# A change to a kernel

A Trainium2 kernel in raw Bass. Each change is traced through the code before it is run; then its result is given, and at the end why.

## The inputs

The reference program's inputs, by name, type and shape:

~~~text
x: float32 [8, 256, 256]
ctx_1024: float32 [8, 120, 256]
mask_1x1xSxS2_ik0: int32 [1, 1, 256, 120]
L0_xattn_w_q: float32 [256, 256]
L0_xattn_w_k: float32 [256, 256]
L0_xattn_w_v: float32 [256, 256]
L0_xattn_w_o: float32 [256, 256]
L0_ffn_gate_w: float32 [256, 64]
L0_ffn_shared_gate_w: float32 [256, 1]
L0_ffn_shared_gate_up_w: float32 [256, 1024]
L0_ffn_shared_down_w: float32 [512, 256]
L0_ffn_expert_gate_up_w: float32 [64, 256, 256]
L0_ffn_expert_down_w: float32 [64, 128, 256]
L1_xattn_W_q: float32 [256, 256]
L1_xattn_b_q: float32 [256]
L1_xattn_W_k: float32 [256, 256]
L1_xattn_b_k: float32 [256]
L1_xattn_W_v: float32 [256, 256]
L1_xattn_b_v: float32 [256]
L1_xattn_W_o: float32 [256, 256]
L1_xattn_b_o: float32 [256]
L1_ffn_gate_weight: float32 [32, 256]
L1_ffn_gate_bias: float32 [32]
L1_ffn_w_gate: float32 [32, 256, 128]
L1_ffn_w_up: float32 [32, 256, 128]
L1_ffn_w_down: float32 [32, 128, 256]
L1_ffn_shared_w_gate: float32 [256, 128]
L1_ffn_shared_w_up: float32 [256, 128]
L1_ffn_shared_w_down: float32 [128, 256]
L1_ffn_anchor_w_gate: float32 [16, 256, 64]
L1_ffn_anchor_w_up: float32 [16, 256, 64]
L1_ffn_anchor_w_down: float32 [16, 64, 256]
~~~

## The kernel

This version passes the check below. Parts that the changes do not touch are left out, as marked.

~~~python
import numpy as np
import concourse.bass as bass
from concourse import mybir
from contextlib import ExitStack
F32 = mybir.dt.float32
I32 = mybir.dt.int32
U32 = mybir.dt.uint32
ALU = mybir.AluOpType
ACT = mybir.ActivationFunctionType
AX = mybir.AxisListType
P = 128
D = 256
NT = 16
NB = 8
SK = 120
H = 16
ROW = 280
E0 = 64
CAP = 128
R1 = 32
NA = 16
E1 = R1 + NA
T1 = 127
TA = 31
K0 = 8
K1 = 7
NEW = 22
EARLY, BESIDE = 1, 3
FRONT, HELD = 4, 18
NBX = 7
NYT = 6
BIG = 65536.0
SEG = 17
DUM = R1 * SEG
SEG_A = DUM + 1
DUM_A = SEG_A + NA * SEG
BIG1 = 131072.0
OFF = 30000.0
NEG = -3.0e38
EPS = 1e-5
NTL = T1 + TA
AHEAD, EVERY = 48, 4
NU = 2 * NT
LEAD = 9
NR = 33856
# ... lines 46 to 71 left out
def tile_order():
    order, anchors = list(range(AHEAD)), list(range(T1, NTL))
    for i in range(AHEAD, T1):
        order.append(i)
        if (i + 1 - AHEAD) % EVERY == 0:
            order.append(anchors.pop(0))
    return order + anchors
ORDER = tile_order()
ROUTED = ORDER.index(T1 - 1) + 1
FIRST_A = ORDER.index(T1)
def beside(i, late):
    i -= late
    m = i + FRONT if i < 0 else FRONT + i // 3
    if (i >= 0 and i % 3) or not 0 <= m < 12 * (BESIDE - EARLY):
        return None, 0
    g, m = EARLY + m // 12, m % 12
    return (("gate", "up")[m % 2], 4 * g + m // 2) if m < 8 else ("down", 4 * g + m - 8)
class Once:
    def __init__(self, engine, sems):
        self.engine, self.sems, self.had = engine, sems, {}
    def wait_ge(self, name, n):
        if n > self.had.get(name, 0):
            self.engine.wait_ge(self.sems[name], n)
            self.had[name] = n
class Chain:
    def __init__(self, sem):
        self.sem, self.n = sem, 0
    def up(self):
        self.n += 1
        return self.sem, 1
WNAMES = ["wq0", "wk0", "wv0", "wo0", "wq1", "wk1", "wv1", "wo1"]
SIGNALS = (
# ... lines 104 to 118 left out
def build(nc, a, out):
    place = constants()[1]
    ncst = sum(n for _, n in place.values())
    buf0 = nc.dram_tensor("buf0", [E0 * P, ROW], F32)
    buf1 = nc.dram_tensor("buf1", [(DUM_A + 1) * P, ROW], F32)
    yb0 = nc.dram_tensor("yb0", [2048 * K0, D], F32)
    yb1 = nc.dram_tensor("yb1", [2048 * 6, D], F32)
    yba = nc.dram_tensor("yba", [2048, D], F32)
    x_d = a["x"].rearrange("b s d -> (b s) d").rearrange("(n p) d -> p n d", p=P)
    out_d = out.rearrange("b s d -> (b s) d").rearrange("(n p) d -> p n d", p=P)
    with ExitStack() as ctx:
        def sb(name, shape, dt=F32):
            return ctx.enter_context(nc.sbuf_tensor(name, shape, dt))
        PS = ctx.enter_context(nc.psum_tensor("PS", [P, 8, 512], F32))
        C = sb("C", [P, ncst])
        def cst(name):
            o, n = place[name]
            return C[:, o:o + n]
        ident, upper, ones = cst("ident"), cst("upper"), cst("ones")
        X = sb("X", [P, NT, D])
        H2T = sb("H2T", [P, 2, NT * P])
        WS1 = sb("WS1", [P, 768])
        BX = sb("BX", [P, 4, ROW])
        XT = sb("XT", [P, 3, 2, P])
        SL = sb("SL", [P, 2, P])
        AC = sb("AC", [P, 3, P])
        AT = sb("AT", [P, 2, P])
        YT = sb("YT", [P, 3, D])
        DF = sb("DF", [P, 4])
        WC = sb("WC", [P, 8])
        DI = sb("DI", [P, NTL], I32)
        TE = sb("TE", [P, NTL])
        TI = sb("TI", [P, NTL], I32)
        JK = sb("JK", [P, 2, 2, 8])
        SS_ = sb("SS_", [P, 2, 512])
        AS_ = sb("AS_", [P, 4, 512])
        BO = sb("BO", [1, D])
        BQK = sb("BQK", [P, 4])
        GB = sb("GB", [P, R1])
        WR1 = sb("WR1", [P, 2, R1])
        SIG = sb("SIG", [P, NT])
        ST = sb("ST", [P, 4, 2, 6])
        MV = sb("MV", [P, 4, 2, 2])
        NW = sb("NW", [P, 4, 2, 2])
        MX = sb("MX", [P, 3, 8])
        BKM = sb("BKM", [P, 2])
        T2_ = sb("T2_", [P, 4, 64])
        KEY = sb("KEY", [P, 4, 64])
        SUM = sb("SUM", [P, 2, 64])
        M8 = sb("M8", [P, 4, 8])
        G8 = sb("G8", [P, 4, 4, 8])
        GS = sb("GS", [P, 4, 16])
        R8 = sb("R8", [P, 4, 2, 8])
        IX = sb("IX", [P, 4, 8], U32)
# ... lines 173 to 175 left out
        RI = sb("RI", [P, 6, 8], I32)
        K8 = sb("K8", [P, 4, 8])
        Z = sb("Z", [P, ROW])
        TU = sb("TU", [P, NTL], I32)
        PAD = sb("PAD", [P, E1], I32)
        TOT = sb("TOT", [P, E1])
        TIL = sb("TIL", [P, E1])
        CUM = sb("CUM", [P, E1])
        CNT = sb("CNT", [P, 8])
        CMP = sb("CMP", [P, E1])
        CNTG = sb("CNTG", [P, 4, 4])
        R = sb("R", [P, NR])
        at = [0]
        def reg(n):
            at[0] += n
            return R[:, at[0] - n:at[0]]
        CT = reg(1920).rearrange("p (c n) -> p c n", c=2)
        for_l0 = at[0]
        CAPM = reg(2 * SK).rearrange("p (n k) -> p n k", n=2)
        MSK = reg(2 * SK).rearrange("p (n k) -> p n k", n=2).bitcast(I32)
        MF = reg(2 * SK).rearrange("p (n k) -> p n k", n=2)
        LG = reg(256).rearrange("p (s e) -> p s e", s=4)
# ... lines 198 to 200 left out
        YLA = reg(4096)
        KALL = reg(3840).rearrange("p (c b e k) -> p c b e k", c=2, b=NB, e=2)
        AW0R = reg(4 * 512)
        AW0 = AW0R.rearrange("p (w c n) -> p w c n", w=4, c=2)
        YL = [YLA[:, 0:2048], YLA[:, 2048:4096], AW0R]
        lo = at[0]
        HH = reg(2 * 512).rearrange("p (s n d) -> p s n d", s=2, n=2)
        HT = reg(2 * 512).rearrange("p (s c t) -> p s c t", s=2, c=2)
        QT = reg(2 * 512).rearrange("p (s c t) -> p s c t", s=2, c=2)
        VAR = reg(NB * 512)
        VA = VAR.rearrange("p (b g e n) -> p b g e n", b=NB, g=8, e=2)
        VAQ = VAR.rearrange("p (b g q d) -> p b g q d", b=NB, g=8, q=4)
        SM = reg(3 * 960).rearrange("p (s h k) -> p s h k", s=3, h=8)
        PT = reg(4 * 512).rearrange("p (s h t) -> p s h t", s=4, h=4)
        CXT = reg(2 * 256).rearrange("p (s c t) -> p s c t", s=2, c=2)
        RCT = reg(2 * 256).rearrange("p (s n) -> p s n", s=2)
        HR = reg(6 * ROW).rearrange("p (s n) -> p s n", s=6)
        BV = reg(D)
        RP = reg(256).rearrange("p (s e) -> p s e", s=4)
        SEL = reg(256).rearrange("p (s e) -> p s e", s=4)
        EQ = reg(12 * R1).rearrange("p (s n) -> p s n", s=2)
# ... lines 222 to 230 left out
        EWR = [R[:, o:o + 768] for o in ring_at]
        BXS = [BX[:, i, :] for i in range(4)] + [R[:, NR - ROW * i:NR - ROW * i + ROW] for i in (3, 2, 1)]
        YTS = [YT[:, i, :] for i in range(3)] + [AS_[:, 3, 0:D], AS_[:, 3, D:2 * D], AS_[:, 2, D:2 * D]]
# ... lines 234 to 237 left out
        WA = R[:, 24576:28672].rearrange("p (l n) -> p l n", l=NA)
        WD = R[0:64, 28672:32768].rearrange("p (l n) -> p l n", l=NA)
        YF = R[:, 0:NT * 1536].rearrange("p (s n) -> p s n", s=NT)
        YA = R[:, 24576:24576 + NT * D].rearrange("p (s n) -> p s n", s=NT)
        CM3 = SG0R[:, 0:E1 * 16].rearrange("p (e j) -> p e j", j=16)
        PADF = SG0R[:, E1 * 16:E1 * 17]
        sg1 = WS1[:, 0:256].rearrange("p (c n) -> p c n", c=2)
        su1 = WS1[:, 256:512].rearrange("p (c n) -> p c n", c=2)
        sd1 = WS1[:, 512:768]
        yv0 = yb0.rearrange("(t k) d -> t (k d)", k=K0)
        yv1 = yb1.rearrange("(t k) d -> t (k d)", k=6)
        yv1p = yv1.rearrange("(n p) m -> p n m", p=P)
        yva = yba.rearrange("(n p) d -> p n d", p=P)
        buf1t = buf1.rearrange("(u p) r -> u p r", p=P)
        S = {name: ctx.enter_context(nc.semaphore(name)) for name in SIGNALS}
        def chunks(name):
            return a[name].rearrange("(c p) n -> p c n", p=P)
        def aw(l, i):
            return (AW1 if l else AW0)[:, i, :, :]
        def ps_scores(u, half):
            return PS[:, (2 * u + half) % 3, :].rearrange("p (h k) -> p h k", k=P)[:, :, 0:SK]
        spot = {}
        def misc(*key):
            return PS[:, spot[key], 0:256]
        def two(ap):
            return ap.rearrange("p (c t) -> p c t", c=2)
        def mm(e, out_, pairs):
            for i, (left, right) in enumerate(pairs):
                m = e.matmul(out_, left, right, start=(i == 0), stop=(i == len(pairs) - 1))
            return m
        def tr2(e, out_, src):
            e.transpose(out_[:, 0:128], src[:, 0:128], ident)
            return e.transpose(out_[:, 128:256], src[:, 128:256], ident)
        def pause(n):
            for _ in range(n):
                yield
        def step(active):
            for g in list(active):
                if next(g, "end") == "end":
                    active.remove(g)
        def result(i):
            j = i - E0
            s = i % NYT if j < 0 else j % NYT
            return s, i // NYT + 1 if j < 0 else (E0 - s + NYT - 1) // NYT + j // NYT + 1
        def all_back(w, i):
            for k in range(i - NYT + 1, i + 1):
                s, n = result(k)
                w.wait_ge(f"yt{s}", 16 * n)
        def width(i):
            return P if ORDER[i] < T1 else 64
        def scattered(w, l, n):
            if l or n >= 0:
                s = n % 6
                w.wait_ge(f"sc{s}", (n // 6 + 1) * 128 if l == 0 else (3 if s < 4 else 2) * 128 + (n // 6 + 1) * 112)
        def waits_x(w, l, n):
            if l == 0:
                w.wait_ge(f"l_x{n // 4}", 16)
            elif n in (0, 2):
                w.wait_ge("d_xc", n // 2 + 1)
            else:
                w.wait_ge("p_xc", 1 if n == 1 else n - 1)
        def sweep(l, main, prepare, finish, first, behind):
            active = [first] if first is not None else []
            lead = LEAD if l else LEAD - 2
            for u in range(-lead if l else 4 - lead, NU + 1):
                if (u + lead) % 4 == 0 and (u + lead) // 4 < NB:
                    active.append(prepare((u + lead) // 4))
                for slot in range(6):
                    main(u, slot)
                    if slot == 4 and u % 2 and 0 <= u - 2:
                        active.append(finish((u - 2) // 2, active))
                    elif u == NU and slot == 5:
                        active.append(finish(NT - 1, active))
                    step(active)
                    if u >= NU - 5 and (slot % 2 or u == NU):
                        step(active)
            active.extend(behind)
            while active:
                step(active)
        block = ctx.enter_context(nc.Block())
        @block.tensor
        def _(e):
            w = Once(e, S)
            def attention(l, behind, ready):
                wq, wk, wv, wo = (aw(l, i) for i in range(4))
                turns = [5, 7]
                reader = {}
                def bank(*key, sem, n):
                    b = turns.pop(0)
                    turns.append(b)
                    if b in reader:
                        w.wait_ge(*reader[b])
                    reader[b] = (sem, n)
                    spot[(l,) + key] = b
                    return PS[:, b, 0:256]
                w.wait_ge(f"l_{WNAMES[4 * l + 1]}", 16)
                w.wait_ge("l_ct", 16)
                if l:
# ... lines 336 to 338 left out
                    w.wait_ge("d_add", 16)
                    w.wait_ge("d_ps", 16)
                    w.wait_ge("d_lg", 16)
                def keys_out(c):
                    for half in range(2):
                        mm(e, PS[:, 2 * c + half, 0:480],
                           [(wk[:, k, c * P:c * P + P], CT[:, k, half * 480:half * 480 + 480]) for k in range(2)]).then_inc(
                               S["s_kt"], 1)
                def values_out(b):
                    w.wait_ge(f"l_{WNAMES[4 * l + 2]}", 16)
                    m = bank("v", b, sem="d_v", n=8 * l + b + 1)
                    mm(e, m[0:SK, :], [(CT[:, k, b * SK:b * SK + SK], wv[:, k, :]) for k in range(2)]).then_inc(S["s_v"], 1)
                def rows_in(b, i):
                    w.wait_ge("l_c", 16)
                    w.wait_ge("d_h", 16 * l + 2 * b + i + 1)
                    tr2(e, bank("ht", 2 * b + i, sem="a_ht", n=16 * l + 2 * b + i + 1), HH[:, b % 2, i, :]).then_inc(S["s_tr"], 1)
                def queries(b, c):
                    w.wait_ge(f"l_{WNAMES[4 * l]}", 16)
                    w.wait_ge("a_ht", 16 * l + 2 * b + 2)
                    m = bank("q", b, c, sem="a_q", n=16 * l + 2 * b + c + 1)
                    mm(e, m, [(wq[:, k, c * P:c * P + P], HT[:, b % 2, k, :]) for k in range(2)]).then_inc(S["s_q"], 1)
                def prepare(b):
                    yield from pause(13)
                    for i in range(2):
                        rows_in(b, i)
                        yield from pause(4)
                    yield from pause(4)
                    for c in range(2):
                        queries(b, c)
                        yield from pause(4)
                    if l == 0 and b + 1 < NB:
                        values_out(b + 1)
                def scores(u):
                    n, b, s = u // 2, u // 4, (u // 4) % 2
                    w.wait_ge("a_q", 16 * l + 2 * b + 2)
                    w.wait_ge("a_kt", 4 * l + 4)
                    w.wait_ge("d_kt", 4 * l + 4)
                    if u > 1:
                        w.wait_ge("a_ex" if l else "d_cap", 64 * l + 2 * u - 1)
                    elif u:
                        w.wait_ge("a_ex" if l else "d_cap", 64 * l + 1)
                    for c in range(2):
                        for half in range(2):
                            r = slice(32 * (2 * (u % 2) + half), 32 * (2 * (u % 2) + half) + 32)
                            x = e.matmul(ps_scores(u, half)[:, 2 * c:2 * c + 2, :], QT[r, s, c, (n % 2) * P:(n % 2) * P + P],
                                         KALL[r, c, b, :, :], start=True, stop=True)
                            if c:
                                x.then_inc(S["s_s"], 1)
                def turn(u, half):
                    z = u % 3
                    w.wait_ge("a_ex", 64 * l + 2 * u + half + 1)
                    if u:
                        if l == 0:
                            w.wait_ge("a_pt", 2 * (u - 1) + half + 1)
                        elif half == 0:
                            w.wait_ge("a_pt", 64 + u)
                        else:
                            w.wait_ge("d_pt", u)
                    for i in range(4):
                        x = e.transpose(PS[0:SK, 3 + half, i * P:i * P + P], SM[:, z, 4 * half + i, :], ident)
                    x.then_inc(S["s_t"], 1)
                def values(u):
# ... lines 401 to 410 left out
                    for what in range(2):
                        for side in range(2):
                            for half in range(2):
                                r = 2 * (u % 2) + half
                                for c in range(2):
                                    q = (r + 2 * c) % 4
                                    left = VA[0:SK, b, 4 * c + r, side, :] if what == 0 else \
                                        cst("pair")[0:SK, 32 * side:32 * side + 32]
                                    x = e.matmul(PS[32 * q:32 * q + 32, 6, 256 * what + P * c:256 * what + P * c + P], left,
                                                 PT[0:SK, 2 * (u % 2) + half, 2 * c + side, :],
                                                 start=(side == 0), stop=(side == 1))
                    x.then_inc(S["s_o"], 1)
                def finish(n, active):
# ... lines 424 to 428 left out
                    if l:
                        w.wait_ge("l_small", 128)
                        pairs.append((ones[0:1, :], BO[0:1, :]))
                    mm(e, bank("wo", n, sem="d_x", n=16 * l + n + 1), pairs).then_inc(S["s_wo"], 1)
                    yield from pause(11)
# ... lines 434 to 437 left out
                    if l == 0:
                        w.wait_ge("l_wr0", 16)
                        m = bank("rt", n, sem="d_lg", n=n + 1)
                        mm(e, m[:, 0:65], [(H2T[:, i, n * P:n * P + P], WR0[:, i, :]) for i in range(2)]).then_inc(S["s_rt"], 1)
                        yield from pause(6)
# ... lines 443 to 453 left out
                    else:
                        w.wait_ge("p_set", 1)
                    m = bank("ps", n, sem="d_ps", n=16 * l + n + 1)
                    mm(e, m[:, 0:wd], [(upper, SEL[:, s, 0:wd]), (ones, SUM[:, k, 0:wd])]).then_inc(S["s_ps"], 1)
                    done.add(n)
# ... lines 459 to 477 left out
                            scores(u + 1)
                done = set()
                if l == 0:
                    keys_out(0)
                    for i in range(2):
                        rows_in(0, i)
                    keys_out(1)
                    for c in range(2):
                        queries(0, c)
                    scores(0)
                    values_out(0)
                    values_out(1)
                else:
                    for c in range(2):
                        keys_out(c)
                    for b in range(NB):
                        values_out(b)
                def tables():
                    while NT - 1 not in done:
                        yield
                    w.wait_ge("d_sum", 33)
                    m = bank("tot", sem="d_tot", n=1)
                    mm(e, m[:, 0:E1], [(ones, SUM[:, 0, 0:E1])]).then_inc(S["s_tot"], 1)
                    yield from pause(10)
                    w.wait_ge("d_cnt", 4)
# ... lines 503 to 510 left out
            def shared(l, nchunk, gate, up, down, ready, groups):
                k = nchunk * groups[0]
                for g in groups:
# ... lines 514 to 517 left out
                    if l == 0:
                        w.wait_ge("l_s0", 32 if g < EARLY else 64)
                        w.wait_ge("d_cap", 64)
                        w.wait_ge("a_pt", 64)
                    else:
                        w.wait_ge("l_small", 128)
                        w.wait_ge("a_ex", 128)
                        w.wait_ge("a_pt", 96)
                        w.wait_ge("d_pt", 32)
                    w.wait_ge("d_cx", 16 * l + 16)
                    z0 = k
                    for i in range(nchunk):
                        ws = k % 2
                        if k > 1:
                            w.wait_ge("d_as", 16 * l + k - 1)
                        mm(e, PS[:, 2 * ws, :], [(gate(c, i), rhs[c]) for c in range(2)])
                        mm(e, PS[:, 2 * ws + 1, :], [(up(c, i), rhs[c]) for c in range(2)]).then_inc(S["s_gu"], 1)
                        k += 1
                        yield from pause(6)
                    for j in range(4):
                        n, bk = 4 * g + j, (4, 6)[j % 2]
                        w.wait_ge("d_as", 16 * l + k)
                        if n > 1:
                            w.wait_ge("d_add", 16 * l + n - 1)
                        mm(e, PS[:, bk, 0:256],
                           [(AS_[:, (z0 + i) % 4, j * P:j * P + P], down(i)) for i in range(nchunk)]).then_inc(S["s_dn"], 1)
# ... lines 544 to 548 left out
            def turn_rows(i):
                j = i if i < E0 else i - E0
                w.wait_ge(f"bx{i % NBX}", 16 * (i // NBX + 1))
                if j > 1:
                    w.wait_ge("d_xt", i - 1)
                tr2(e, PS[:, j % 2, 0:256], BXS[i % NBX][:, 0:D]).then_inc(S["s_ta"], 1)
            w.wait_ge("d_as", 4 * EARLY)
            w.wait_ge("d_add", 4 * EARLY)
            w.wait_ge("d_lg", 16)
            w.wait_ge("d_ps", 16)
            def shared_step(what, k):
                if what == "down":
# ... lines 561 to 564 left out
                    mm(e, PS[:, 6 + j % 2, 0:256],
                       [(AS_[:, i, j * P:j * P + P], SD0L[:, i, :]) for i in range(4)]).then_inc(S["s_dn"], 1)
                    return
                g, i = k // 4, k % 4
                rhs = [H2T[:, c, g * 512:g * 512 + 512] for c in range(2)]
# ... lines 570 to 610 left out
            def shared_behind():
                def half(g, weights):
                    w.wait_ge("l_small", 128)
                    w.wait_ge("a_h2t", 16 + 4 * g + 4)
                    w.wait_ge("a_ex", 128)
                    w.wait_ge("a_pt", 96)
                    w.wait_ge("d_pt", 32)
                    if g > 1:
                        w.wait_ge("d_as", 16 + g - 1)
                    return mm(e, PS[:, 2 * (g % 2) + (weights is su1), :],
                              [(weights[:, c, :], H2T[:, c, g * 512:g * 512 + 512]) for c in range(2)])
                def downs(g):
                    w.wait_ge("d_cx", 32)
                    w.wait_ge("d_as", 16 + g + 1)
                    for j in range(4):
                        if g and j % 2 == 0:
                            w.wait_ge("d_add", 16 + 4 * (g - 1) + j + 2)
                        o = 256 * (j % 2)
                        e.matmul(PS[:, (4, 6)[j // 2], o:o + 256], AS_[:, g, j * P:j * P + P], sd1,
                                 start=True, stop=True).then_inc(S["s_dn"], 1)
# ... lines 631 to 693 left out
        def _(e):
            w = Once(e, S)
            def clears():
                w.wait_ge("p_z", 1)
                b0f = buf0.rearrange("a b -> (a b)").rearrange("(p r n) -> p r n", p=P, n=ROW)
                y0f = yb0.rearrange("a b -> (a b)").rearrange("(p r n) -> p r n", p=P, n=D)
                for r in range(0, 64, 8):
                    e.dma_start(b0f[:, r:r + 8, :], Z[:, :].unsqueeze(1).broadcast_to([P, 8, ROW])).then_inc(S["z_b0"], 16)
                for k in range(16):
                    w.wait_ge("s_s", 2 * k + 2)
                    e.dma_start(y0f[:, 8 * k:8 * k + 8, :], Z[:, 0:D].unsqueeze(1).broadcast_to([P, 8, D])).then_inc(S["z_y0"], 16)
            def w_load(i):
                dst, src, sem = (AW1 if i > 3 else AW0)[:, i % 4, :, :], chunks(WNAMES[i]), S["l_" + WNAMES[i]]
                if i % 4 < 3:
                    e.dma_start(dst, src).then_inc(sem, 16)
                else:
                    e.dma_start(dst[:, 0, :], src[:, 0, :]).then_inc(sem, 16)
                    e.dma_start(dst[0:64, 1, :], src[64:P, 1, :]).then_inc(sem, 16)
                    e.dma_start(dst[64:P, 1, :], src[0:64, 1, :]).then_inc(sem, 16)
            def x_load(i):
                e.dma_start(X[:, 4 * i:4 * i + 4, :], x_d[:, 4 * i:4 * i + 4, :]).then_inc(S[f"l_x{i}"], 16)
# ... lines 715 to 728 left out
            for dst, src in (
                    (BV, a["bv"].partition_broadcast(P)), (BO[:, :], a["bo"].unsqueeze(0)), (BQK[:, :], a["bqk"]),
                    (GB[:, :], a["gbias"].partition_broadcast(P)), (WR1[:, :, :], chunks("gate1")),
                    (sg1, chunks("sg1")), (su1, chunks("su1")), (sd1, a["sd1"])):
                e.dma_start(dst, src).then_inc(S["l_small"], 16)
            def w1_load(g):
                es = slice(4 * g, 4 * g + 4)
                e.dma_start(W1[:, es, :], a["w1"][:, es, :]).then_inc(S[f"w1_{g}"], 16)
            def e0_load(i):
                s = i % NEW
                if 5 <= i < NEW:
                    w.wait_ge("s_s", 64)
                    w.wait_ge("s_o", 32)
                    w.wait_ge("s_wo", 16)
                if i >= NEW:
                    w.wait_ge("s_y", i - NEW + 1)
                e.dma_start(EWR[s], a["ew"][i]).then_inc(S[f"ew{s // 2}"], 16)
# ... lines 746 to 752 left out
            def bx0_load(i):
                if i >= NBX:
                    w.wait_ge("s_ta", i - NBX + 1)
                    w.wait_ge("d_wc", i - NBX + 1)
                elif i >= 4:
                    w.wait_ge("s_dn", 4 * EARLY)
                e.dma_start(BXS[i % NBX], buf0[i * P:i * P + P, :]).then_inc(S[f"bx{i % NBX}"], 16)
# ... lines 760 to 801 left out
            def pad(x):
                w.wait_ge("d_pad", 1)
                r = e.value_load(PAD[0:1, x:x + 1], min_val=0, max_val=DUM_A * P)
                e.dma_start(buf1[bass.ds(r, P), :], Z[:, :]).then_inc(S["pad_s"], 16)
            for x in range(4):
                pad(x)
            def bx1_load(i):
# ... lines 809 to 822 left out
                elif i == FIRST_A:
                    w.wait_ge("pad_s", 16 * 12)
                    w.wait_ge("pad_a", 16 * 16)
                w.wait_ge("s_ta", E0 + max(0, i - NBX + 1))
                w.wait_ge("d_wc", E0 + max(0, i - NBX + 1))
                g = E0 + i
                e.dma_start(BXS[g % NBX], buf1t[bass.ds(r, 1), :, :].rearrange("a p r -> (a p) r")).then_inc(
                    S[f"bx{g % NBX}"], 16)
            def yf_load(n):
                if n == 0:
                    w.wait_ge("s_y", E0 + ROUTED)
                    all_back(w, E0 + ROUTED - 1)
                e.dma_start(YF[:, 2 * n:2 * n + 2, :], yv1p[:, 2 * n:2 * n + 2, :]).then_inc(S[f"yf{n % 4}"], 16)
# ... lines 836 to 852 left out
        def _(e):
# ... lines 854 to 873 left out
            def main(u, slot):
                at_now[:] = [u, slot]
            def keep_pace(l):
                u, slot = at_now
                if 0 <= u < NU:
                    if l == 0:
                        w.wait_ge(("d_cap", "d_cap", "d_mx", "d_mx", "a_ex", "a_ex")[slot], 2 * u + (1, 2, 1, 2, 2, 2)[slot])
                    else:
                        w.wait_ge(("d_mx", "a_ex", "d_mx", "a_ex", "a_ex", "a_ex")[slot], 64 + 2 * u + (1, 1, 2, 2, 2, 2)[slot])
            def finish_of(l):
                def finish(n, active):
                    yield from pause(38 if l else 30)
                    yield from scatter(l, n)
                return finish
            def nothing(*_):
                yield
            sweep(0, main, nothing, finish_of(0), None, [])
            def put_back(i, yb, bound):
                w.wait_ge("a_yt", i + 1)
                w.wait_ge("d_di", i + 1)
                j = i if i < E0 else i - E0
                e.indirect_dma_start(
                    out=yb[:, :], out_offset=bass.IndirectOffsetOnAxis(ap=DI[:, j:j + 1].bitcast(U32), axis=0),
                    in_=(YTS0 if i < E0 else YTS)[result(i)[0]], in_offset=None, bounds_check=bound, oob_is_err=False).then_inc(
                        S[f"yt{result(i)[0]}"], 16)
# ... lines 899 to 924 left out
        def _(e):
# ... lines 926 to 931 left out
            def attention(l, behind, ready):
                def rstd(s, m, sem):
                    ve, rs = NW[:, s, 0, 0:m], NW[:, s, 1, 0:m]
                    e.activation(ve, ve, ACT.Ln).then_inc(*own.up())
                    w.wait_ge("a_own", own.n)
                    e.activation(rs, ve, ACT.Exp, scale=-0.5).then_inc(S[sem], 1)
                def keys_in(half):
                    w.wait_ge("s_kt", 4 * l + half + 1)
                    src = PS[:, half, 0:480].rearrange("p (b k) -> p b k", b=4)
                    for side in range(2):
                        dst = KALL[:, 0, 4 * half:4 * half + 4, side, :]
                        if l == 0:
                            w.wait_ge("l_c", 16)
                            e.activation(dst, src, ACT.Copy, scale=cst("side")[:, side:side + 1]).then_inc(S["a_kt"], 1)
                        else:
                            w.wait_ge("d_bq", 2)
                            e.activation(dst, src, ACT.Identity, bias=BKM[:, side:side + 1],
                                         scale=cst("side")[:, side:side + 1]).then_inc(S["a_kt"], 1)
                def spread(b):
                    w.wait_ge("d_ln", 8 * l + b + 1)
                    rstd(b % 2, 2, "a_ln")
                def rows_in(b, i):
                    w.wait_ge("s_tr", 16 * l + 2 * b + i + 1)
                    if b > 1:
                        w.wait_ge("s_q", 16 * l + 2 * b - 2)
                    e.copy(HT[:, b % 2, :, i * P:i * P + P], two(misc(l, "ht", 2 * b + i))).then_inc(S["a_ht"], 1)
                def queries_in(b, c):
                    w.wait_ge("s_q", 16 * l + 2 * b + c + 1)
                    if b > 1:
                        w.wait_ge("s_s", 64 * l + 8 * (b - 1))
                    if l == 0:
                        e.activation(QT[:, b % 2, c, :], misc(l, "q", b, c), ACT.Copy, scale=0.25).then_inc(S["a_q"], 1)
                    else:
                        w.wait_ge("d_bq", 2)
                        e.activation(QT[:, b % 2, c, :], misc(l, "q", b, c), ACT.Identity, bias=BQK[:, c:c + 1],
                                     scale=0.25).then_inc(S["a_q"], 1)
                if l == 0:
# ... lines 969 to 978 left out
                def prepare(b):
                    yield from pause(6)
                    spread(b)
                    yield from pause(7)
                    for i in range(2):
                        rows_in(b, i)
                        yield from pause(4)
                    yield from pause(4)
                    for c in range(2):
                        queries_in(b, c)
                        yield from pause(4)
                def exps(u, half):
                    z = u % 3
                    src = SM[:, z, 4 * half:4 * half + 4, :] if l == 0 else ps_scores(u, half)
                    w.wait_ge("d_mx", 64 * l + 2 * u + half + 1)
                    if l and u > 2:
                        w.wait_ge("s_t", 64 + 2 * (u - 3) + half + 1)
                    for i in range(4):
                        h = 4 * half + i
                        x = e.activation(SM[:, z, h, :], src[:, i, :], ACT.Exp, bias=MX[:, z, h:h + 1])
                    x.then_inc(S["a_ex"], 1)
                def turned(u, half):
                    r = 2 * (u % 2) + half
                    w.wait_ge("s_t", 64 * l + 2 * u + half + 1)
                    if u > 1:
                        w.wait_ge("s_o", 32 * l + u - 1)
                    e.copy(PT[0:SK, r, :, :], PS[0:SK, 3 + half, :].rearrange("p (h t) -> p h t", h=4)).then_inc(S["a_pt"], 1)
                def rest(n):
                    s = n % 2
                    w.wait_ge("s_o", 32 * l + 2 * n + 2)
                    if n > 1:
                        w.wait_ge("d_cx", 16 * l + n - 1)
                    e.activation(RCT[:, s, :], PS[:, 6, 256:512], ACT.Ln).then_inc(*own.up())
                    w.wait_ge("a_own", own.n)
                    e.activation(RCT[:, s, :], RCT[:, s, :], ACT.Exp, scale=-1.0).then_inc(S["a_rc"], 1)
                def finish(n, active):
# ... lines 1015 to 1026 left out
                    if l == 0:
                        yield from pause(4)
                        w.wait_ge("d_lg", n + 1)
                        e.activation(SIG[:, n:n + 1], SIG[:, n:n + 1], ACT.Exp, scale=-1.0).then_inc(S["a_sig"], 1)
                        yield from pause(2)
# ... lines 1032 to 1066 left out
            def pad(x):
                w.wait_ge("d_pad", 1)
                r = e.value_load(PAD[0:1, x:x + 1], min_val=0, max_val=DUM_A * P)
                e.dma_start(buf1[bass.ds(r, P), :], Z[:, :]).then_inc(S["pad_t" if x < 8 else "pad_a"], 16)
# ... lines 1071 to 1087 left out
            def yt_out(i):
                j = i if i < E0 else i - E0
                w.wait_ge("s_y", i + 1)
                w.wait_ge("d_wc", i + 1)
                slot, n = result(i)
                if n > 1:
                    w.wait_ge(f"yt{slot}", 16 * (n - 1))
                if slot > 2:
                    w.wait_ge("s_dn", 4 * EARLY if i < E0 else 32)
                e.activation((YTS0 if i < E0 else YTS)[slot], PS[:, 4 + j % 2, 0:256], ACT.Copy, scale=WC[:, j % 8:j % 8 + 1]).then_inc(
                    S["a_yt"], 1)
# ... lines 1099 to 1116 left out
                def gate(g):
                    w.wait_ge("s_gu", 16 + g + 1)
                    w.wait_ge("d_as", 16 + g - 1)
                    e.activation(SS_[:, g % 2, :], PS[:, 2 * (g % 2), :], ACT.Silu).then_inc(S["a_ss"], 1)
# ... lines 1121 to 1139 left out
            def wa_load(g):
                ls = slice(2 * g, 2 * g + 2)
                e.dma_start(WA[:, ls, :], a["wa"][:, ls, :]).then_inc(S["wa"], 16)
                e.dma_start(WD[:, ls, :], a["wd"][:, ls, :]).then_inc(S["wa"], 16)
# ... lines 1144 to 1170 left out
        def _(e):
# ... lines 1172 to 1174 left out
            def attention(l, route, rows, first, behind, ready, xc):
                def values_in(b):
                    m = misc(l, "v", b)[0:SK, :].rearrange("p (g e d) -> p g e d", g=8, e=2)
                    w.wait_ge("s_v", 8 * l + b + 1)
                    if l == 0:
                        w.wait_ge("p_va", 1)
                        e.tensor_copy(VAQ[0:SK, b, :, 0:4:3, :], m).then_inc(S["d_v"], 1)
                    else:
                        w.wait_ge("s_o", 32)
                        e.tensor_tensor(VAQ[0:SK, b, :, 0:4:3, :], m, BV[0:SK, :].rearrange("p (g e d) -> p g e d", g=8, e=2),
                                        ALU.add).then_inc(S["d_v"], 1)
                def cap_values():
                    w.wait_ge("l_mask", 16)
                    e.tensor_scalar(MF, MSK, 0.0, None, ALU.is_equal).then_inc(*dv.up())
                    w.wait_ge("dv", dv.n)
                    e.tensor_scalar(CAPM, MF, NEG, -NEG, ALU.mult, ALU.add).then_inc(*dv.up())
                    w.wait_ge("dv", dv.n)
                    e.scalar_tensor_tensor(out=CAPM, in0=MF, scalar=-1.0e9, in1=CAPM, op0=ALU.mult, op1=ALU.add).then_inc(*dv.up())
                    w.wait_ge("dv", dv.n)
                def keys_in():
                    for half in range(2):
                        w.wait_ge("s_kt", 4 * l + half + 3)
                        src = PS[:, 2 + half, 0:480].rearrange("p (b k) -> p b k", b=4)
                        for side in range(2):
                            dst, keep = KALL[:, 1, 4 * half:4 * half + 4, side, :], cst("side")[:, side:side + 1]
                            if l == 0:
                                e.tensor_scalar(dst, src, keep, None, ALU.mult).then_inc(S["d_kt"], 1)
                            else:
                                e.tensor_scalar(dst, src, BQK[:, 3:4], keep, ALU.add, ALU.mult).then_inc(S["d_kt"], 1)
                def stats(ns, s):
                    for i, n in enumerate(ns):
# ... lines 1206 to 1243 left out
                    values_in(0)
                    values_in(1)
                else:
                    keys_in()
                    for b in range(NB):
                        values_in(b)
                def cap(u, half):
                    n, z = u // 2, u % 3
                    w.wait_ge("s_s", 2 * u + half + 1)
                    if u > 2:
                        w.wait_ge("s_t", 2 * (u - 3) + half + 1)
                    e.scalar_tensor_tensor(
                        out=SM[:, z, 4 * half:4 * half + 4, :], in0=ps_scores(u, half), scalar=-1.0e9,
                        in1=CAPM[:, n % 2, :].unsqueeze(1).broadcast_to([P, 4, SK]),
                        op0=ALU.max, op1=ALU.min).then_inc(S["d_cap"], 1)
                def highest(u, half):
                    z, hs = u % 3, slice(4 * half, 4 * half + 4)
                    if l == 0:
                        w.wait_ge("d_cap", 2 * u + half + 1)
                    else:
                        w.wait_ge("s_s", 64 + 2 * u + half + 1)
                    if u > 2:
                        w.wait_ge("a_ex", 64 * l + 2 * (u - 3) + half + 1)
                    e.tensor_reduce(MX[:, z, hs], ps_scores(u, half) if l else SM[:, z, hs, :], AX.X, ALU.max,
                                    negate=True).then_inc(S["d_mx"], 1)
                def turned(u):
                    w.wait_ge("s_t", 64 + 2 * u + 2)
                    if u > 1:
                        w.wait_ge("s_o", 32 + u - 1)
                    e.tensor_copy(PT[0:SK, 2 * (u % 2) + 1, :, :], PS[0:SK, 4, :].rearrange("p (h t) -> p h t", h=4)).then_inc(
                        S["d_pt"], 1)
                def divide(n):
                    s = n % 2
                    w.wait_ge("a_rc", 16 * l + n + 1)
                    w.wait_ge("s_o", 32 * l + 2 * n + 2)
                    if n > 1:
                        w.wait_ge("s_wo", 16 * l + n - 1)
                    e.tensor_tensor(CXT[:, s, :, :], two(PS[:, 6, 0:256]), two(RCT[:, s, :]), ALU.mult).then_inc(S["d_cx"], 1)
# ... lines 1282 to 1297 left out
                def main(u, slot):
                    here, v = 0 <= u < NU, u - 1
                    if u == NU:
                        if slot == 2 and l:
                            turned(v)
                        elif slot == 5:
                            divide(NT - 1)
                        return
                    if slot == 0 and here:
                        cap(u, 0) if l == 0 else highest(u, 0)
# ... lines 1308 to 1319 left out
            def shared(l, nchunk, ready, add, groups):
                k = nchunk * groups[0]
                for g in groups:
                    while NT - 1 not in ready:
                        yield
                    for i in range(nchunk):
# ... lines 1326 to 1329 left out
                        if nchunk * (g - (2 if nchunk == 1 else 0)) + i >= 4 or l:
                            w.wait_ge("s_dn", max(0, 16 * l + (4 * g if nchunk == 4 else 4 * (g - 3))))
                        e.tensor_tensor(AS_[:, z, :], SS_[:, ws, :], PS[:, 2 * ws + 1, :], ALU.mult).then_inc(S["d_as"], 1)
                        k += 1
# ... lines 1334 to 1339 left out
            def route0(n):
# ... lines 1341 to 1345 left out
                t = dv.n
                e.tensor_copy(SIG[:, n:n + 1], m[:, 64:65]).then_inc(S["d_lg"], 1)
                yield
                w.wait_ge("dv", t)
                e.max(M8[:, s, :], LG[:, s, :]).then_inc(*dv.up())
                t = dv.n
                yield
# ... lines 1353 to 1375 left out
            def rows0(n):
                s, k = n % 4, n % 2
                PO = misc(0, "ps", n)[:, 0:64]
                w.wait_ge("s_ps", n + 1)
                e.scalar_tensor_tensor(out=T1_[:, s, :], in0=PO, scalar=float(CAP), in1=SEL[:, s, :],
                                       op0=ALU.is_lt, op1=ALU.mult).then_inc(*dv.up())
                e.tensor_tensor(T2_[:, s, :], cst("nb0"), PO, ALU.subtract).then_inc(S["d_ps"], 1)
                if n:
                    w.wait_ge("d_sum", n)
                w.wait_ge("d_sel", n + 1)
                e.tensor_tensor(SUM[:, 1 - k, :], SUM[:, k, :], SEL[:, s, :], ALU.add).then_inc(S["d_sum"], 1)
                yield
                w.wait_ge("d_ps", n + 1)
                e.tensor_tensor(KEY[:, s, :], T1_[:, s, :], T2_[:, s, :], ALU.mult).then_inc(*dv.up())
                t = dv.n
                yield
                w.wait_ge("dv", t)
                e.max(K8[:, s, :], KEY[:, s, :]).then_inc(*dv.up())
                t = dv.n
                yield
                w.wait_ge("dv", t)
                e.tensor_scalar(RI[:, n % 6, :], K8[:, s, :], -1.0, BIG, ALU.mult, ALU.add).then_inc(S["d_ri"], 1)
            def add0(n, bank):
                e.scalar_tensor_tensor(out=X[:, n, :], in0=PS[:, bank, 0:256], scalar=SIG[:, n:n + 1], in1=X[:, n, :],
                                       op0=ALU.mult, op1=ALU.add).then_inc(S["d_add"], 1)
# ... lines 1401 to 1410 left out
            def matches(i, scalar):
                j = i if i < E0 else i - E0
                ids, dd, ww = (BXS[i % NBX][:, o:o + 8] for o in (256, 264, 272))
                e.scalar_tensor_tensor(out=JK[:, j % 2, 0, :], in0=ids, scalar=scalar, in1=dd, op0=ALU.is_equal, op1=ALU.mult,
                                       accum_out=DF[:, j % 4:j % 4 + 1]).then_inc(*dv.up())
                t = dv.n
                if j > 7:
                    w.wait_ge("a_yt", i - 7)
                e.scalar_tensor_tensor(out=JK[:, j % 2, 1, :], in0=ids, scalar=scalar, in1=ww, op0=ALU.is_equal, op1=ALU.mult,
                                       accum_out=WC[:, j % 8:j % 8 + 1]).then_inc(S["d_wc"], 1)
                w.wait_ge("dv", t)
                e.tensor_scalar(DI[:, j:j + 1], DF[:, j % 4:j % 4 + 1], OFF, None, ALU.add).then_inc(S["d_di"], 1)
            def xt_copy(i):
                j = i if i < E0 else i - E0
                w.wait_ge("s_ta", i + 1)
                if j > 2:
                    w.wait_ge("s_g", i - 2)
                e.tensor_copy(XT[:, j % 3, :, :], two(PS[:, j % 2, 0:256])).then_inc(S["d_xt"], 1)
# ... lines 1429 to 1466 left out
            def route1(n):
# ... lines 1468 to 1486 left out
                for g in range(4):
                    e.max(G8[:, s, g, :], scb[:, 8 * g:8 * g + 8]).then_inc(*dv.up())
                t = dv.n
                yield
# ... lines 1491 to 1494 left out
                w.wait_ge("dv", t)
                e.max(M8[:, s, :], gs).then_inc(*dv.up())
                t = dv.n
                yield
# ... lines 1499 to 1515 left out
                yield
                w.wait_ge("dv", max(t, tk))
                e.max(M8[:, s, :], mk).then_inc(*dv.up())
                t = dv.n
                w.wait_ge("dv", t)
# ... lines 1521 to 1557 left out
                w.wait_ge("dv", t)
                e.tensor_reduce(EW8[:, s, 0:6], eq, AX.X, ALU.add).then_inc(*dv.up())
                t = dv.n
                e.memset(idf[:, 7:8], -1.0).then_inc(*dv.up())
                e.memset(hr[:, 278:280], 0.1).then_inc(*dv.up())
                yield
                w.wait_ge("dv", t)
                e.tensor_reduce(SC1[:, s, 1:2], EW8[:, s, 0:6], AX.X, ALU.add).then_inc(*dv.up())
                t = dv.n
                w.wait_ge("dv", t)
# ... lines 1568 to 1575 left out
            def totals():
                w.wait_ge("s_tot", 1)
                e.tensor_copy(TOT[:, :], misc(1, "tot")[:, 0:E1]).then_inc(S["d_tot"], 1)
                w.wait_ge("d_tot", 1)
                w.wait_ge("s_wo", 32)
                e.tensor_tensor(PADF[:, :], TOT[:, :], cst("nb1"), ALU.subtract).then_inc(*dv.up())
                w.wait_ge("dv", dv.n)
                e.tensor_scalar(PAD[:, :], PADF[:, :], BIG1, None, ALU.add).then_inc(S["d_pad"], 1)
            def rows1(n):
# ... lines 1585 to 1587 left out
                PO = misc(1, "ps", n)[:, 0:E1]
                w.wait_ge("s_ps", 16 + n + 1)
                e.tensor_tensor(T2_[:, s, 0:E1], cst("nb1"), PO, ALU.subtract).then_inc(S["d_ps"], 1)
                yield
                w.wait_ge("d_ps", 16 + n + 1)
                e.tensor_tensor(KEY[:, s, 0:E1], SEL[:, s, 0:E1], T2_[:, s, 0:E1], ALU.mult).then_inc(*dv.up())
                t = dv.n
                yield
                w.wait_ge("dv", t)
                e.max(K8[:, s, :], KEY[:, s, 0:E1]).then_inc(*dv.up())
                t = dv.n
                yield
# ... lines 1600 to 1603 left out
                def gated(g):
                    w.wait_ge("a_ss", 16 + g + 1)
                    w.wait_ge("s_gu", 16 + g + 1)
                    w.wait_ge("s_dn", 16)
                    e.tensor_tensor(AS_[:, g, :], SS_[:, g % 2, :], PS[:, 2 * (g % 2) + 1, :], ALU.mult).then_inc(S["d_as"], 1)
                def add(g):
                    for j in (0, 2):
                        n = 4 * g + j
                        w.wait_ge("s_dn", 16 + n + 2)
                        e.tensor_tensor(X[:, n:n + 2, :], two(PS[:, (4, 6)[j // 2], :]), X[:, n:n + 2, :], ALU.add).then_inc(
                            S["d_add"], 2)
# ... lines 1615 to 1629 left out
            def tables():
# ... lines 1631 to 1635 left out
                w.wait_ge("dv", dv.n)
                e.tensor_reduce(TIL[:, :], CM3, AX.X, ALU.add).then_inc(*dv.up())
                yield
                w.wait_ge("dv", dv.n)
# ... lines 1640 to 1674 left out
            def yf_add(n):
                yl = YF[:, n, :]
                w.wait_ge(f"yf{n // 2 % 4}", 16 * (n // 8 + 1))
                e.tensor_tensor(yl[:, 0:768], yl[:, 0:768], yl[:, 768:1536], ALU.add).then_inc(*dv.up())
                t = dv.n
                w.wait_ge("dv", t)
                w.wait_ge("d_add", 32)
                e.tensor_tensor(X[:, n, :], X[:, n, :], yl[:, 512:768], ALU.add).then_inc(*dv.up())
                e.tensor_tensor(yl[:, 0:256], yl[:, 0:256], yl[:, 256:512], ALU.add).then_inc(*dv.up())
                w.wait_ge("dv", dv.n)
                e.tensor_tensor(X[:, n, :], X[:, n, :], yl[:, 0:256], ALU.add).then_inc(S["d_xf"], 1)
# ... lines 1686 to 1707 left out
def by_partition(gate, up, down=None):
    n = gate.shape[0]
    both = np.stack([gate.reshape(n, 2, P, -1), up.reshape(n, 2, P, -1)], 3)
    a = both.transpose(2, 0, 1, 3, 4).reshape(P, n, -1)
    return a if down is None else np.concatenate([a, down.transpose(1, 0, 2)], 2)
def kernel(**inputs):
# ... lines 1714 to 1740 left out
    for name, v in arrays.items():
        v = np.ascontiguousarray(v)
        feed["in_" + name] = v
        args[name] = nc.dram_tensor("in_" + name, v.shape, mybir.dt.from_np(v.dtype), kind="ExternalInput").ap()
    out = nc.dram_tensor("out_0", (NB, 256, D), F32, kind="ExternalOutput").ap()
# ... lines 1746 to 1749 left out
~~~

## The check

Each version is built for the chip and then run in the instruction-level simulator with its race detector on. The run must end, and the outputs must be finite and agree with the reference within bounds. A version can fail by a data race, a semaphore race, a deadlock, NaN or inf, wrong values, a read of memory that it has not written, or a refusal by the build. The simulator fills memory that was never written with NaN and refuses most reads of bytes that still belong to an earlier tile.

## Change 1, to the kernel above

~~~diff
--- before.py
+++ after.py
@@ -254,8 +254,8 @@
             return a[name].rearrange("(c p) n -> p c n", p=P)
         def aw(l, i):
             return (AW1 if l else AW0)[:, i, :, :]
-        def ps_scores(u, half):
-            return PS[:, (2 * u + half) % 3, :].rearrange("p (h k) -> p h k", k=P)[:, :, 0:SK]
+        def ps_scores(l, u, half):
+            return PS[:, (2 * u + half) % 3 if l else half, :].rearrange("p (h k) -> p h k", k=P)[:, :, 0:SK]
         spot = {}
         def misc(*key):
             return PS[:, spot[key], 0:256]
@@ -320,7 +320,7 @@
             w = Once(e, S)
             def attention(l, behind, ready):
                 wq, wk, wv, wo = (aw(l, i) for i in range(4))
-                turns = [5, 7]
+                turns = [5, 7] if l else [5, 7, 2]
                 reader = {}
                 def bank(*key, sem, n):
                     b = turns.pop(0)
@@ -373,14 +373,14 @@
                     w.wait_ge("a_q", 16 * l + 2 * b + 2)
                     w.wait_ge("a_kt", 4 * l + 4)
                     w.wait_ge("d_kt", 4 * l + 4)
-                    if u > 1:
-                        w.wait_ge("a_ex" if l else "d_cap", 64 * l + 2 * u - 1)
+                    if l == 0:
+                        w.wait_ge("d_cap", 2 * u)
                     elif u:
-                        w.wait_ge("a_ex" if l else "d_cap", 64 * l + 1)
+                        w.wait_ge("a_ex", 64 + max(1, 2 * u - 1))
                     for c in range(2):
                         for half in range(2):
                             r = slice(32 * (2 * (u % 2) + half), 32 * (2 * (u % 2) + half) + 32)
-                            x = e.matmul(ps_scores(u, half)[:, 2 * c:2 * c + 2, :], QT[r, s, c, (n % 2) * P:(n % 2) * P + P],
+                            x = e.matmul(ps_scores(l, u, half)[:, 2 * c:2 * c + 2, :], QT[r, s, c, (n % 2) * P:(n % 2) * P + P],
                                          KALL[r, c, b, :, :], start=True, stop=True)
                             if c:
                                 x.then_inc(S["s_s"], 1)
@@ -528,6 +528,9 @@
                     z0 = k
                     for i in range(nchunk):
                         ws = k % 2
+                        if k == 1:
+                            w.wait_ge("d_ps", 16)
+                            w.wait_ge("d_lg", 16)
                         if k > 1:
                             w.wait_ge("d_as", 16 * l + k - 1)
                         mm(e, PS[:, 2 * ws, :], [(gate(c, i), rhs[c]) for c in range(2)])
@@ -989,7 +992,7 @@
                         yield from pause(4)
                 def exps(u, half):
                     z = u % 3
-                    src = SM[:, z, 4 * half:4 * half + 4, :] if l == 0 else ps_scores(u, half)
+                    src = SM[:, z, 4 * half:4 * half + 4, :] if l == 0 else ps_scores(l, u, half)
                     w.wait_ge("d_mx", 64 * l + 2 * u + half + 1)
                     if l and u > 2:
                         w.wait_ge("s_t", 64 + 2 * (u - 3) + half + 1)
@@ -1253,7 +1256,7 @@
                     if u > 2:
                         w.wait_ge("s_t", 2 * (u - 3) + half + 1)
                     e.scalar_tensor_tensor(
-                        out=SM[:, z, 4 * half:4 * half + 4, :], in0=ps_scores(u, half), scalar=-1.0e9,
+                        out=SM[:, z, 4 * half:4 * half + 4, :], in0=ps_scores(l, u, half), scalar=-1.0e9,
                         in1=CAPM[:, n % 2, :].unsqueeze(1).broadcast_to([P, 4, SK]),
                         op0=ALU.max, op1=ALU.min).then_inc(S["d_cap"], 1)
                 def highest(u, half):
@@ -1264,7 +1267,7 @@
                         w.wait_ge("s_s", 64 + 2 * u + half + 1)
                     if u > 2:
                         w.wait_ge("a_ex", 64 * l + 2 * (u - 3) + half + 1)
-                    e.tensor_reduce(MX[:, z, hs], ps_scores(u, half) if l else SM[:, z, hs, :], AX.X, ALU.max,
+                    e.tensor_reduce(MX[:, z, hs], ps_scores(l, u, half) if l else SM[:, z, hs, :], AX.X, ALU.max,
                                     negate=True).then_inc(S["d_mx"], 1)
                 def turned(u):
                     w.wait_ge("s_t", 64 + 2 * u + 2)
~~~

### Trace

1. The hunks, in the diff's order.
 - `ps_scores` gains `l`. In layer 0 the scores of a half go to bank `half` (0 or 1); in layer 1 they keep the rotation `(2 * u + half) % 3`.
 - In the tensor engine's `attention`, `turns` becomes `[5, 7, 2]` for layer 0.
 - `scores` now waits for `d_cap` at `2 * u` in layer 0, and for `a_ex` at `64 + max(1, 2 * u - 1)` in layer 1 for u > 0. The matmul destination uses the new signature.
 - `shared` on the tensor engine adds waits for `d_ps` 16 and `d_lg` 16 at `k == 1`.
 - `exps`, `cap` and `highest` pass `l` to `ps_scores`.

2. Signature and shapes. The printed callers in `scores`, `exps`, `cap` and `highest` all pass three arguments. The view is still 4 x 120 columns of one 512-column bank, so each matmul stays inside one bank. `l` is the parameter of each enclosing `attention`. No tensor grows. This closes.

3. Do layer 0 scores overwrite banks 0 and 1 too early? For u = 0 the wait is `d_cap` 0, which does nothing, but `a_kt` 4 and `d_kt` 4 cover both key readers.
 - For u = 1 the wait is `d_cap` 2, which is `cap(0,0)` and `cap(0,1)`.
 - For u = 16 it is 32, the last increment of `cap(15,1)`. For u = 31 it is 62, that of `cap(30,1)`.
 - `cap` is the only printed layer 0 reader of those scores in PSUM, since `highest` and `exps` read `SM` there. The single-copy banks are protected.

4. Can that stronger wait close a cycle? `cap(u,1)` needs `s_s` at 2u + 2, which `scores(u)` gives, and `s_t` at 2(u - 3) + 2, which an older `turn` gives. Neither needs `scores(u + 1)`. The main loop's exact slots are left out, but these two waits do not reach forward.

5. Layer 1 counts. For u = 1 the wait is 64 + max(1, 1) = 65, as the old branch gave. For u = 2 it is 67, and for u = 31 it is 125; the old form gave the same. The old banks are also kept, so this is unchanged.

6. Who else uses bank 2 in layer 0? `keys_out(c)` writes `PS[:, 2 * c + half, 0:480]`, so `keys_out(1)` writes banks 2 and 3. The vector engine's `keys_in` waits for `s_kt` at `4 * l + half + 3` and reads `PS[:, 2 + half, 0:480]`. Bank 2 is therefore read twice after `s_kt` 3, once per `side`, and each read increments `d_kt`.

7. The rotation by hand in the printed layer 0 prologue.
 - `keys_out(0)` writes banks 0 and 1.
 - `rows_in(0, 0)` pops 5, leaving [7, 2, 5]. `rows_in(0, 1)` pops 7, leaving [2, 5, 7].
 - `keys_out(1)` writes banks 2 and 3.
 - `queries(0, 0)` pops 2, leaving [5, 7, 2]. It writes `PS[:, 2, 0:256]` directly after the keys were put there.
 - `queries(0, 1)` takes 5, `values_out(0)` takes 7, and `values_out(1)` takes 2 with reader `a_q` 1.

8. Does anything hold `queries(0, 0)` until the keys are out of bank 2? `bank` waits only under `if b in reader:`, and `reader` starts as `{}` with only 5 and 7 entered so far. Bank 2 has no entry, so no wait is emitted. The other waits in `queries` are `l_wq0` at 16 and `a_ht` at 2. The first printed `d_kt` wait on this engine is in `scores(0)`, which comes after both `queries` calls.

9. Could `a_ht` 2 carry the order indirectly? ScalarE's `rows_in` waits for `s_tr` 1 and 2, given by transposes issued before `keys_out(1)`. Those transposes need `d_h` 1 and 2. The vector engine must give both before it can pass `s_kt` 3, otherwise the tensor engine could never reach `keys_out(1)`. Thus `d_h` is upstream of the key reads and cannot prove that they are done. ScalarE's own `keys_in` reads banks 0 and 1 after `s_kt` 1 and 2, and it names no `d_kt`. `l_wq0` counts a weight load and carries nothing from VectorE. ScalarE's prologue is partly left out, but its printed `rows_in` has no wait for the vector key copies.

10. Consequence. The tensor engine writes columns 0 to 255 of bank 2 on all partitions while the vector engine may still be reading columns 0 to 479 of it. This is a write against a read of the same bytes. The Trainium skill's PSUM page also says that a TensorE write and a VectorE read in the same bank and quadrant at once raise a collision, and that guards should be per bank. Matmul completion order on the tensor engine orders the two writes but gives no order to the vector read between them. If the query product lands first, half the keys of heads in chunk 1 would also be replaced by query values.

11. Later layer 0 use of bank 2. After the first pass, `reader[2]` exists, so `values_out(1)` waits for `a_q` 1, and later tenants wait for their predecessors' readers. Layer 0 scores no longer touch bank 2. The fault is confined to the first tenancy.

12. Handover to layer 1 and to `shared`. The printed layer 1 waits `d_add` 16, `d_ps` 16 and `d_lg` 16 come before its `keys_out`, so the last route users of bank 2 are covered.
 - In `shared`, k = 1 gives `ws` = 1 and bank 2, hence the added waits.
 - Could those block the tensor engine before it has issued the matmul of `ps` 15? Its `finish` issues `rt`, pauses 6, then more left-out lines, then `ps`. Whether `shared` can reach k = 1 before that depends on its left-out entry gate and the left-out filling of `ready`. This is an open hang risk that the printed lines do not decide. It would also arise only at the end of layer 0.

13. Weighing. The unguarded first use of bank 2 by `queries(0, 0)` against `keys_in` on the vector engine is in the printed lines, depends on no loop schedule, and is met in the opening microseconds of layer 0. The possible hang in `shared` is later and undecided. Wrong values would be only a result of the same missing order. The forecast is a data race on PSUM bank 2, reported by the race detector.

Verdict before the run: it fails with a data race (chance of passing: 4 in 100).

### Result

The version failed with a data race.

~~~text
PsumBankConflict: PSUM bank conflict (core 0): DVE READ(PS) and the earlier PE WRITE(PS) both use PSUM bank 2, partitions 0-31, and nothing orders them: the earlier instruction is PE instruction #14 and engine DVE is only synchronized with PE instructions through #10.
Prior Instruction I-72 :  PE Matmult out=[dt.float32@PS_set+1024:[[4096, 128], [1, 256]]] in=[dt.float32@R_set+15232:[[33856, 128], [1, 256]], dt.float32@R_set+12160:[[33856, 128], [1, 128]]] start_tensor_calc=False stop_tensor_calc=True tile_size=(128, 128) tile_position=(0, 0)  update:S[s_q]++1
Current Instruction I-19293 : DVE TensorScalarPtr wait:S[s_kt]>=3 out=[dt.float32@R_set+9984:[[33856, 128], [240, 4], [1, 120]]] in=[dt.float32@PS_set+1024:[[4096, 128], [1, 480]], dt.float32@C_set+825:[[891, 128], [1, 1]]] op0=AluOpType.mult reverse0=False op1=AluOpType.bypass reverse1=False apply_transpose=False is_tensor_scalar_addr=False is_scalar_tensor_tensor=False is_tensor_tensor_scan=False negate_second_output=False  update:S[d_kt]++1
~~~

## Trying a fix

Steps 6 to 10 found this fault. PE instruction #14, the Matmult that raises `s_q` into `PS_set+1024`, is the query product of `queries(0, 0)`. The DVE read waiting for `s_kt` 3 is `keys_in`. The first tenant of bank 2 must wait for `d_kt` 2, both sides' reads.

~~~diff
--- before.py
+++ after.py
@@ -322,5 +322,5 @@
                 wq, wk, wv, wo = (aw(l, i) for i in range(4))
                 turns = [5, 7] if l else [5, 7, 2]
-                reader = {}
+                reader = {} if l else {2: ("d_kt", 2)}
                 def bank(*key, sem, n):
                     b = turns.pop(0)
~~~

The seeded entry makes `queries(0, 0)` wait until both VectorE reads of bank 2 are complete; the reads of bank 3 need no wait there. The key copies do not need the query product, since the passing version already awaits `d_kt` 4 soon afterwards. The main risk is the one the race hid: `shared` may ask for `d_ps` 16 at `k == 1` before PE has issued the last prefix product, which would deadlock. The left-out gate decides that. Chance of passing: 50 in 100.

The patched version passed the check.

The pass confirms the wait for `d_kt` 2 and shows no deadlock at `k == 1`; no chip ran it. The patch cures the fault, giving up the overlap of `queries(0, 0)`, and of what PE issues after it, with the bank 2 key reads. "since the passing version already awaits `d_kt` 4 soon afterwards" proves nothing: that wait is in `scores(0)`, after both queries. The run shows that the key copies do not need the query product. No other printed place needs mending.

## Why change 1 failed

A PSUM bank may get a new PE tenant only when the earlier tenant's readers are done; queue order on PE does not make PE wait for VectorE's reads. The Trainium skill's PSUM page asks for such guards by bank and quadrant, or simply by bank. Before the change, bank 2 was outside the rotation, and `scores(0)` waited for `d_kt` 4. A chip could be harmed too: a PE write at the same time as that read raises `PSUM_COLLISION` and can spoil the read, and a write that lands first replaces keys not yet read (not run).

The trace in hindsight. The forecast was right: steps 7 and 8 decided it, with step 9 ruling out an indirect order through `a_ht`. Step 10 is wrong in "half the keys of heads in chunk 1": the first query product covers 256 of the 960 chunk 1 key columns, about 27 per cent, namely two batches of 120 and 16 columns of a third. Step 12 left a hang in `shared` open because of left-out lines; the patched version keeps those `k == 1` waits and completes, so the simulator shows no hang. Its pass also bears out step 11 on later tenancies. Step 9 rested partly on a left-out ScalarE prologue.

To carry over. When a PSUM bank is added to a rotation whose guard is a table of earlier readers, check who used the bank before its first turn, and whether the table holds an entry that waits for that reader, or an earlier wait already covers it.
